# A change to a kernel

A Trainium2 kernel in raw Bass. Each change is traced through the code before it is run; then its result is given, and at the end why.

## The inputs

From the reference program:

~~~python
kernel_name = 'mk_xattn_ffn_d2_seqx_r8_1f17cd'
~~~

The reference program's inputs, by name, type and shape:

~~~text
x: float32 [8, 128, 512]
ctx_4096: float32 [8, 128, 512]
mask_1x1xSxS2_ff0: float32 [1, 1, 128, 128]
L0_xattn_Wq: float32 [512, 512]
L0_xattn_bq: float32 [512]
L0_xattn_Wk: float32 [512, 512]
L0_xattn_bk: float32 [512]
L0_ffn_W: float32 [512, 512]
L0_ffn_b: float32 [512]
L0_ffn_A: float32 [64, 512]
L0_ffn_B: float32 [512, 64]
L0_ffn_gate_w: float32 [4, 512]
L0_ffn_gate_b: float32 [4]
L1_xattn_q_proj_w: float32 [4096, 512]
L1_xattn_k_proj_w: float32 [1024, 512]
L1_xattn_v_proj_w: float32 [1024, 512]
L1_xattn_o_proj_w: float32 [512, 4096]
L1_xattn_q_norm_w: float32 [128]
L1_xattn_k_norm_w: float32 [128]
L1_ffn_gate_w: int32 [512, 1792]
L1_ffn_gate_z: int32 [4, 1792]
L1_ffn_gate_s: float32 [4, 1792]
L1_ffn_up_w: int32 [512, 1792]
L1_ffn_up_z: int32 [4, 1792]
L1_ffn_up_s: float32 [4, 1792]
L1_ffn_down_w: int32 [1792, 512]
L1_ffn_down_z: int32 [14, 512]
L1_ffn_down_s: float32 [14, 512]
~~~

## The kernel

This version passes the check below. Parts that the changes do not touch are left out, as marked.

~~~python
from contextlib import ExitStack
import concourse.bass as bass
from concourse import mybir
F32 = mybir.dt.float32
F32R = mybir.dt.float32r
I32 = mybir.dt.int32
ALU = mybir.AluOpType
ACT = mybir.ActivationFunctionType
AX_X = mybir.AxisListType.X
P = 128
T = 8
HALF = T // 2
D = 512
KT = D // P
TOK = T * P
NKV = 8
REP = 4
RANKS = (8, 16, 32, 64)
RMAX = RANKS[-1]
NR = len(RANKS)
F = 1792
UNITS = F // P
EPS = 1e-5
SCALE0 = 1.0 / float(D) ** 0.5
SCALE1 = 1.0 / float(P) ** 0.5
RING = 4
FIRST = 8
WQ0, WKEY, WFFN, WVAL = 12, 16, 24, 28
WGRP = 36
STEPS = NKV * T
DONE = T + STEPS
BODY = 2 * T
def cross_attention_ffn(nc, x, ctx, ctxT, wk0, wq0, bqk, wkey, wffn, wval, agT, bTb, gate_b, norm_w, mask,
                        wqo, ffn_w, ffn_z, up_s, gd_s, out):
    with ExitStack() as stack:
        def sb(name, shape, dt=F32):
            return stack.enter_context(nc.sbuf_tensor(name, shape, dt))
        def sem(name):
            return stack.enter_context(nc.semaphore(name))
        resid = sb("resid", [P, T, D])
# ... lines 41 to 45 left out
        sq = sb("sq", [P, D])
        norm = sb("norm", [P, 2, D])
        headT = sb("headT", [P, D])
        score = sb("score", [P, D])
        prob = sb("prob", [P, D])
        probT_hi = sb("probT_hi", [P, D], F32R)
        probT_lo = sb("probT_lo", [P, D], F32R)
# ... lines 53 to 55 left out
        vcur_lo = sb("vcur_lo", [P, P], F32R)
        ident = sb("ident", [P, P])
        mask_sb = sb("mask_sb", [P, P])
        mhalf = sb("mhalf", [P, T])
# ... lines 60 to 72 left out
        msq = sb("msq", [P, 2, REP])
        rms = sb("rms", [P, 2, REP])
        nmax = sb("nmax", [P, T])
        rsum = sb("rsum", [P, T])
        rinv = sb("rinv", [P, T])
        sc = sb("sc", [P, T, NR])
        pmax = sb("pmax", [P, T, NR])
        ind = sb("ind", [P, T, NR - 1])
        QUART = KT * TOK
        q0T = kv[:, 0:QUART].rearrange("p (m n) -> p m n", m=KT)
        k0T = kv[:, QUART:2 * QUART].rearrange("p (m n) -> p m n", m=KT)
        ctxn = kv[:, 2 * QUART:3 * QUART].rearrange("p (b n) -> p b n", b=T)
        xnT32 = kv[:, 3 * QUART:4 * QUART].rearrange("p (m n) -> p m n", m=KT)
        o = 2 * QUART
        hs = kv[:, o:o + T * RMAX].rearrange("p (b n) -> p b n", b=T)
        hmT = kv[0:RMAX + 1, o + T * RMAX:o + T * RMAX + TOK]
        o += T * RMAX + TOK
        btb_sb = kv[0:RMAX + 1, o:o + D]
        ag_sb = kv[:, o + D:o + D + KT * (RMAX + NR)].rearrange("p (m n) -> p m n", m=KT)
        keyT = kv[:, 0:2 * QUART]
        val = kv[:, 2 * QUART:4 * QUART]
        UW = 3 * D
        GATE, UP, DOWN = (slice(k * D, (k + 1) * D) for k in range(3))
        def unit_raw(par, which):
            a = par * (2 * UW + D) + which * UW
            return kv[:, a:a + (D if which == 2 else UW)]
        accT = kv[:, 2 * QUART:3 * QUART].rearrange("p (c n) -> p c n", c=KT)
        def unit_w(par, part):
            return split[:, par, part * D:(part + 1) * D]
        def unit_h(par, part):
            a = (2 * par + part) * TOK
            return split[:, 2:4, :].rearrange("p b n -> p (b n)")[:, a:a + TOK]
        def wbuf(b, part):
            return split[:, b, part * KT * D:(part + 1) * KT * D].rearrange("p (m n) -> p m n", m=KT)
        ctxT_hi = split[:, 2, :].rearrange("p (m n) -> p m n", m=KT)
        ctxT_lo = split[:, 3, :].rearrange("p (m n) -> p m n", m=KT)
        KQ_BANK = (0, 1, 2, 3, 6, 7)
        WQ_BUF, WO_BUF = (1, 2), (0, 3)
        def chunk_dst(c, part):
            if c < WQ0:
                k, h = c // 3, c % 3 - 1
                if h < 0:
                    return wbuf(0, part)[:, k, :]
                return (ctxT_hi, ctxT_lo)[part][:, k, h * D:(h + 1) * D]
            if c < WKEY:
                return wbuf(1, part)[:, c - WQ0, :]
            if c < WFFN:
                return wbuf((c - WKEY) // KT, part)[:, c % KT, :]
            if c < WVAL:
                return wbuf(0, part)[:, c - WFFN, :]
            if c < WGRP:
                return wbuf(1 - (c - WVAL) // KT, part)[:, c % KT, :]
            g, k = divmod(c - WGRP, 2 * KT)
            return wbuf((WQ_BUF if k < KT else WO_BUF)[g % 2], part)[:, k % KT, :]
        def chunk_raw(c):
            if c < FIRST:
                return kv[:, 3 * QUART + c * D:3 * QUART + (c + 1) * D]
            return raw[:, c % RING, :]
        def as32(ap):
            return ap.bitcast(F32)
        def heads(ap):
            return ap.rearrange("p (h n) -> p h n", h=REP)
        def over(col, n):
            return col.unsqueeze(2).to_broadcast([P, col.shape[1], n])
        def tile(t):
            return slice(t * P, (t + 1) * P)
        def ln_buf(k, t):
            return raw[:, t % RING, :] if k == 3 else (headT, score)[t % 2][:]
        def ln_bank(k, t):
            return bank[(4, 5, 0, 1, 4, 5, 7, 0)[t] if k == 3 else 4 + t % 2]
        LN_GROUPS = ((0, HALF), (HALF, T - 1), (T - 1, T))
        bank = [stack.enter_context(nc.psum_tensor(f"bank{i}", [P, D], F32)) for i in range(8)]
        s_first = [sem(f"first_loaded{i}") for i in range(FIRST)]
        s_raw = [sem(f"raw_loaded{i}") for i in range(RING)]
        s_x = [sem("x_loaded0"), sem("x_loaded1")]
        s_ctxn = sem("ctx_loaded")
        s_small = sem("small_loaded")
        s_lora = sem("lora_loaded")
        s_const = sem("const_ready")
        s_wqk = sem("wqk_ready")
        s_hi = sem("chunk_hi")
        s_loc = sem("ctx_chunk_lo")
        s_lo = sem("chunk_lo")
        s_st = sem("ln_stats")
        s_ag = sem("ln_mean_var")
        s_ve = sem("ln_var_eps")
        s_rstd = sem("ln_rstd")
        s_xn = sem("ln_normed")
        s_xt = sem("ln_transposed")
# ... lines 162 to 169 left out
        s_ri0 = sem("rinv0")
        s_pt0 = sem("probs0_transposed")
        s_pe0 = sem("probs0_copied")
        s_pv0 = sem("pv0")
        s_at0 = sem("attended0")
        s_ka = sem("key_product")
        s_ks = sem("key_squares")
        s_km = sem("key_meansq")
        s_kr = sem("key_rms")
        s_kn = sem("key_normed")
        s_kt = sem("key_transposed")
        s_ke = sem("key_copied")
        s_h = sem("lora_down_product")
        s_rt = sem("routing_chain")
        s_ht = sem("lora_transposed")
        s_one = sem("ones_row")
        s_he = sem("lora_copied")
        s_w = sem("ffn0_product")
        s_add = sem("resid_added")
# ... lines 189 to 201 left out
        s_ri = sem("rinv")
# ... lines 203 to 234 left out
        block = stack.enter_context(nc.Block())
        def lo_done(eng, c):
            if isinstance(c, int) and c < WQ0 and c % 3:
                eng.wait_ge(s_loc, c - c // 3)
            elif isinstance(c, int) and c < WQ0:
                eng.wait_ge(s_lo, c // 3 + 1)
            else:
                eng.wait_ge(s_lo, c - WQ0 + KT + 1)
        def at(p, k):
            return k if p is None else BODY * p + k
        def unit_at(p, k):
            return k if p is None else 2 * p + k
        gate1 = (headT, sq)
        @block.sync
        def _(sp):
            def load(c, src):
                if c >= FIRST + RING:
                    lo_done(sp, c - RING)
                sp.dma_start(chunk_raw(c), src).then_inc(s_first[c] if c < FIRST else s_raw[c % RING], 16)
            for k in range(KT):
# ... lines 255 to 257 left out
                if k in (1, 2):
                    half = slice(HALF * (k - 1), HALF * k)
                    sp.dma_start(resid[:, half, :], x[half].rearrange("b p d -> p b d")).then_inc(s_x[k - 1], 16)
            for dst, src in ((bias, bqk), (nw, norm_w), (mask_sb, mask), (gb, gate_b.to_broadcast([P, NR])),
                             (gds, gd_s)):
                sp.dma_start(dst[:], src).then_inc(s_small, 16)
            for c in range(WQ0, WGRP):
# ... lines 265 to 267 left out
                if c == WKEY - 1:
                    sp.dma_start(ctxn, ctx.rearrange("b p d -> p b d")).then_inc(s_ctxn, 16)
                if c == WFFN - 1:
                    sp.wait_ge(s_pv0, T)
                    sp.dma_start(ag_sb, agT).then_inc(s_lora, 16)
                    sp.dma_start(btb_sb, bTb).then_inc(s_lora, 16)
            for k in range(2 * KT):
                load(WGRP + k, wqo[k])
            def next_group_chunk(i, p):
                c = WGRP + T + i
                lo_done(sp, WGRP + T + at(p, i) - RING)
                sp.dma_start(raw[:, c % RING, :], wqo[T + i if p is None else BODY * p + (T + i)]).then_inc(s_raw[c % RING], 16)
            with sp.Fori(0, STEPS // BODY - 1) as p:
# ... lines 281 to 284 left out
            def load_unit(i, par):
                for which, src in ((0, ffn_w[i]), (1, ffn_z[bass.ds(i, 1), :].to_broadcast([P, UW])),
                                   (2, up_s[bass.ds(i, 1), :].to_broadcast([P, D]))):
                    dst = unit_raw(par, which)
                    sp.dma_start(dst if which == 2 else dst.bitcast(I32), src).then_inc(s_uw[par], 16)
# ... lines 290 to 297 left out
            for t in range(T):
                sp.wait_ge(s_add, DONE + t + 1)
                sp.dma_start(out[t], resid[:, t, :]).then_inc(s_out, 16)
            sp.wait_ge(s_out, 16 * T)
        @block.gpsimd
        def _(pool):
            pool.memset(ident[:], 0.0).then_inc(s_const, 1)
            pool.memset(mhalf[:], -0.5).then_inc(s_const, 1)
            pool.memset(eps[:], EPS).then_inc(s_const, 1)
            pool.wait_ge(s_const, 1)
            pool.affine_select(out=ident[:], in_=ident[:], compare_op=ALU.not_equal, fill=1.0, base=0,
                               pattern=[[-1, P]], channel_multiplier=1).then_inc(s_const, 1)
            pool.wait_ge(s_const, 4)
            def lo(c, n=None):
                pool.wait_ge(s_hi, (c if n is None else n) + 1)
                pool.tensor_tensor(chunk_dst(c, 1), chunk_raw(c), as32(chunk_dst(c, 0)),
                                   ALU.subtract).then_inc(s_lo, 1)
            def ln_rstd(k, h):
                n = 2 * k + h
                first, end = LN_GROUPS[h] if k == 3 else (HALF * h, HALF * (h + 1))
                cols, size = slice(first, end), end - first
                pool.wait_ge(s_ag, T * k + end)
                pool.tensor_tensor(veps[:, cols], mv[:, cols, 1], eps[:, 0:size], ALU.add).then_inc(s_ve, 1)
                pool.wait_ge(s_ve, n + 1)
                pool.tensor_tensor(rstd[:, cols], veps[:, cols], mhalf[:, 0:size], ALU.pow).then_inc(s_rstd, 1)
            def rms_of(par, n, s_in, s_mid, s_done):
                pool.wait_ge(s_in, n)
                pool.tensor_tensor(msq[:, par, :], ssq[:, par, :], eps[:, 0:REP], ALU.add).then_inc(s_mid, 1)
                pool.wait_ge(s_mid, n)
                pool.tensor_tensor(rms[:, par, :], msq[:, par, :], mhalf[:, 0:REP], ALU.pow).then_inc(s_done, 1)
            for k in range(2):
                lo(3 * k)
            ln_rstd(0, 0)
            lo(3 * 2)
            lo(3 * 3)
            ln_rstd(0, 1)
            for c in range(WQ0, WFFN):
                lo(c)
            ln_rstd(1, 0)
            for m in range(2 * T):
                rms_of(m % 2, m + 1, s_ks, s_km, s_kr)
                if m == 1:
                    ln_rstd(1, 1)
                if T + 1 <= m < T + 1 + KT:
                    lo(WFFN + m - (T + 1))
            for c in range(WVAL, WVAL + 2 * KT):
                lo(c)
            for h in range(2):
                ln_rstd(2, h)
            for c in range(WGRP, WGRP + KT):
                lo(c)
            def up_scale(i, p):
                n, par = unit_at(p, i), i % 2
                pool.wait_ge(s_us, n + 1)
                pool.tensor_tensor(unit_raw(par, 0)[:, UP], unit_raw(par, 1)[:, UP], unit_raw(par, 2), ALU.mult)\
                    .then_inc(s_um, 1)
            def up_lo(i, p):
                n, par = unit_at(p, i), i % 2
                pool.wait_ge(s_uh, n + 1)
                pool.tensor_tensor(unit_w(par, 2), unit_raw(par, 0)[:, UP], as32(unit_w(par, 1)), ALU.subtract)\
                    .then_inc(s_ul, 1)
            def hidden_lo(i, p, h):
                n, par = unit_at(p, i), i % 2
                pool.wait_ge(s_hh, 2 * n + h + 1)
                pool.tensor_tensor(unit_h(par, 1)[:, h * D:(h + 1) * D], norm[:, h, :],
                                   as32(unit_h(par, 0)[:, h * D:(h + 1) * D]), ALU.subtract).then_inc(s_hl, 1)
            def gate_add(i, p, h):
                g = (score, prob)[h]
                pool.wait_ge(s_g0, 2 * (2 * unit_at(p, i) + h) + 2)
                pool.tensor_tensor(g[:], g[:], gate1[h][:], ALU.add).then_inc(s_ga, 1)
            def unit(i, p):
                more = p is not None or i < UNITS - 1
                gate_add(i, p, 0)
                if i >= 1:
                    hidden_lo(i - 1, p, 1)
                if more:
                    up_scale(i + 1, p)
                gate_add(i, p, 1)
                hidden_lo(i, p, 0)
                if more:
                    up_lo(i + 1, p)
            def step(j, p):
# ... lines 380 to 382 left out
                if 0 <= j + 2 and (p is not None or j + 2 < STEPS):
                    i = j + 2
                    pool.wait_ge(s_ri, at(p, i) + 1)
                    pool.tensor_tensor(heads(prob[:]), heads(prob[:]), over(rinv[:, 0:REP], P), ALU.mult)\
                        .then_inc(s_pn, 1)
                if j == -1:
# ... lines 389 to 397 left out
            for j in range(STEPS - BODY, STEPS):
# ... lines 399 to 406 left out
                if j == STEPS - 4:
                    ln_rstd(3, 0)
            ln_rstd(3, 1)
            ln_rstd(3, 2)
            for h in range(2):
                gate_add(0, None, h)
# ... lines 413 to 421 left out
        def _(act):
            def hi(c, p=None):
                turn = (c - FIRST) // RING if p is None else (c - FIRST) // RING + p * (BODY // RING)
                if c < FIRST:
                    act.wait_ge(s_first[c], 16)
                else:
                    act.wait_ge(s_raw[c % RING], 16 * (turn + 1))
                act.activation(chunk_dst(c, 0), chunk_raw(c), ACT.Copy).then_inc(s_hi, 1)
            def ln_hi(k, t, keep=False):
                n = T * k + t
                act.wait_ge(s_xt, n + 1)
                src = ln_bank(k, t)[:].rearrange("p (m n) -> p m n", m=KT)
                if keep:
                    act.activation(xnT32[:, :, tile(t)], src, ACT.Copy)
                act.activation(xnT_hi[:, :, tile(t)], src, ACT.Copy).then_inc(s_xhi, 1)
            for c in range(WQ0):
                hi(c)
            for t in range(2):
                ln_hi(0, t)
            hi(WQ0)
            act.wait_ge(s_small, 80)
            for n in range(4 * KT):
                m, h = (n % (2 * KT)) // 2, n % 2
                is_q = n // (2 * KT)
                act.wait_ge(s_kq, n + 1)
                dst = (k0T, q0T)[is_q]
                act.activation(dst[:, m, h * D:(h + 1) * D], bank[KQ_BANK[n % 6]][:], ACT.Identity,
                               bias=bias[:, KT * (1 - is_q) + m:KT * (1 - is_q) + m + 1]).then_inc(s_kqe, 1)
                if n + 2 < T:
                    ln_hi(0, n + 2)
                if 1 <= n < KT:
                    hi(WQ0 + n)
                if 2 * KT <= n < 3 * KT:
                    hi(WKEY + n - 2 * KT)
            for c in range(WKEY + KT, WFFN):
                hi(c)
            p0 = norm[:].rearrange("p a n -> p (a n)")
            for b in range(T):
                act.wait_ge(s_nm0, b // HALF + 1)
                act.activation(p0[:, tile(b)], bank[4 + b // HALF][:, tile(b % HALF)], ACT.Exp,
                               bias=nmax[:, b:b + 1], scale=SCALE0, accum_out=rsum[:, b:b + 1]).then_inc(s_ex0, 1)
            for h in range(2):
                act.wait_ge(s_pt0, HALF * (h + 1))
                act.activation((headT, sq)[h][:], bank[6 + h][:], ACT.Copy).then_inc(s_pe0, 1)
            def squares(src, par, s_done):
                for h in range(REP):
                    done = act.activation(sq[:, tile(h)], src[:, tile(h)], ACT.Square, scale=float(P) ** -0.5,
                                          accum_out=ssq[:, par, h:h + 1])
                done.then_inc(s_done, 1)
            act.wait_ge(s_wqk, 1)
            act.wait_ge(s_pv0, T)
            for m in range(2 * T + 2):
                if m < 2 * T:
                    act.wait_ge(s_ka, m + 1)
                    if m >= 2:
                        act.wait_ge(s_kr, m - 1)
                    if m >= 1:
                        act.wait_ge(s_ks, m)
                    squares(bank[6 + m % 2], m % 2, s_ks)
                if 5 <= m < 5 + T:
                    ln_hi(1, m - 5, keep=True)
                if m >= 2:
                    n = m - 2
                    act.wait_ge(s_kt, n + 1)
                    g0 = REP * (n // T)
                    act.activation(keyT.rearrange("p (g n) -> p g n", g=NKV)[:, g0:g0 + REP, tile(n % T)],
                                   heads(bank[2 + n % 2][:]), ACT.Copy, scale=wqk[:, 0:1]).then_inc(s_ke, 1)
                if T + 1 <= m < T + 1 + KT:
                    hi(WFFN + m - (T + 1))
            for c in range(WVAL, WVAL + KT):
                if c == WVAL:
                    act.wait_ge(s_ka, 2 * T)
                hi(c)
            for h in range(2):
                act.wait_ge(s_ht, HALF * (h + 1))
                act.activation(hmT[0:RMAX, h * D:(h + 1) * D], bank[4 + h][0:RMAX, :], ACT.Copy).then_inc(s_he, 1)
            act.wait_ge(s_w, T)
            for c in range(WVAL + KT, WGRP):
                hi(c)
            def copy_values(m):
                act.wait_ge(s_v, m + 1)
                vb, t = divmod(m, T)
                act.activation(val[:, t * NKV * P + vb * D:t * NKV * P + (vb + 1) * D], bank[6 + m % 2][:],
                               ACT.Copy).then_inc(s_ve1, 1)
            for m in range(2 * T - 3):
                copy_values(m)
# ... lines 508 to 511 left out
            def step(j, p):
                def valid(k):
                    return 0 <= k and (p is not None or k < STEPS)
                if valid(j + 1):
                    i = j + 1
                    g = i // T if p is None else 2 * p + i // T
                    if i >= 1 or p is not None:
                        act.wait_ge(s_e, at(p, i))
                    act.activation(vcur_hi[:], val[:, bass.ds(g * P + (i % T) * NKV * P, P)], ACT.Copy)\
                        .then_inc(s_vh, 1)
                if valid(j + 2):
                    act.wait_ge(s_b, at(p, j + 2) + 1)
                    act.activation(headT[:], bank[1][:], ACT.Copy).then_inc(s_qt, 1)
                if valid(j + 3):
                    act.wait_ge(s_a, at(p, j + 3) + 1)
                    squares(bank[0], 0, s_sq)
                if valid(j + 1):
                    act.wait_ge(s_d, at(p, j + 1) + 1)
                    act.activation(probT_hi[:], bank[3][:], ACT.Copy).then_inc(s_pt, 1)
                if valid(j + 2):
                    i = j + 2
# ... lines 533 to 546 left out
                if valid(j + 1):
                    act.wait_ge(s_e, at(p, j + 1) + 1)
                    act.activation(aoT_hi[:], bank[6][:], ACT.Copy).then_inc(s_ah, 1)
            def up_hi(i, p):
                n, par = unit_at(p, i), i % 2
                act.wait_ge(s_um, n + 1)
                if i >= 2:
                    act.wait_ge(s_u, 2 * (n - 1))
                act.activation(unit_w(par, 1), unit_raw(par, 0)[:, UP], ACT.Copy).then_inc(s_uh, 1)
            for j in range(-3, 0):
                step(j, None)
# ... lines 558 to 571 left out
            def gate_scale(i, p, h):
                n, par = unit_at(p, i), i % 2
                if h == 0:
                    act.wait_ge(s_gs, n + 1)
                for k in range(2):
                    act.wait_ge(s_gp, KT * (2 * n + h) + k + 1)
                    if i >= 1 and k == 0:
                        act.wait_ge(s_hm, 2 * (n - 1) + h + 1)
                    if i >= 1 and k == 1:
                        act.wait_ge(s_ga, 2 * (n - 1) + h + 1)
                    act.activation((score, prob)[h][:] if k == 0 else gate1[h][:], bank[k][:], ACT.Copy,
                                   scale=gate_s[:, par, k:k + 1]).then_inc(s_g0, 1)
            def silu(i, p, h):
                n = unit_at(p, i)
                act.wait_ge(s_gc, 2 * (2 * n + h + 1))
                act.activation((score, prob)[h][:], (score, prob)[h][:], ACT.Silu).then_inc(s_si, 1)
            def gate_scales(i, p):
                act.activation(gate_s[:, i % 2, :], gds[:, bass.ds(unit_at(p, i), 1), 0:KT], ACT.Copy)\
                    .then_inc(s_gs, 1)
            def down_scales(i, p):
                act.activation(down_s[:, i % 2, :], gds[:, bass.ds(unit_at(p, i), 1), KT:2 * KT], ACT.Copy)\
                    .then_inc(s_ds, 1)
            def hidden_hi(i, p, h):
                n, par = unit_at(p, i), i % 2
                act.wait_ge(s_hm, 2 * n + h + 1)
                if i >= 2:
                    act.wait_ge(s_dn, T * (n - 2) + HALF * (h + 1))
                act.activation(unit_h(par, 0)[:, h * D:(h + 1) * D], norm[:, h, :], ACT.Copy).then_inc(s_hh, 1)
            def unit(i, p):
                gate_scale(i, p, 0)
# ... lines 602 to 632 left out
        def _(dve):
            def ln_tile_stats(t):
                dve.bn_stats(st[:, t, :], resid[:, t, :]).then_inc(s_st, 1)
            def ln_stats(k, h, first=None, end=None, done=0):
                first, end = HALF * h if first is None else first, HALF * (h + 1) if end is None else end
                for t in range(first + done, end):
                    ln_tile_stats(t)
                for t in range(first, end):
                    dve.wait_ge(s_st, T * k + t + 1)
                    dve.bn_aggr(mv[:, t, :], st[:, t, :]).then_inc(s_ag, 1)
            def ln_norm(k, t):
                n = T * k + t
                group = [h for h, (first, _) in enumerate(LN_GROUPS) if t >= first][-1] if k == 3 else t // HALF
                dve.wait_ge(s_rstd, 2 * k + group + 1)
                ring = RING if k == 3 else 2
                if n >= ring and not (k == 3 and t < ring):
                    dve.wait_ge(s_xt, n - ring + 1)
                dve.tensor_scalar(ln_buf(k, t), resid[:, t, :], mv[:, t, 0:1], rstd[:, t:t + 1],
                                  ALU.subtract, ALU.mult).then_inc(s_xn, 1)
            def ln_lo(k, t):
                n = T * k + t
                dve.wait_ge(s_xhi, n + 1)
                dve.tensor_tensor(xnT_lo[:, :, tile(t)], ln_bank(k, t)[:].rearrange("p (m n) -> p m n", m=KT),
                                  as32(xnT_hi[:, :, tile(t)]), ALU.subtract).then_inc(s_xlo, 1)
            def ctx_lo(c):
                dve.wait_ge(s_hi, c + 1)
                dve.tensor_tensor(chunk_dst(c, 1), chunk_raw(c), as32(chunk_dst(c, 0)), ALU.subtract)\
                    .then_inc(s_loc, 1)
            for k in range(KT):
                for h in range(2):
                    ctx_lo(3 * k + 1 + h)
                if k in (1, 2):
                    if k == 2:
                        ln_norm(0, 0)
                        ln_norm(0, 1)
                    dve.wait_ge(s_x[k - 1], 16)
                    ln_stats(0, k - 1)
            dve.wait_ge(s_small, 80)
            dve.tensor_tensor(wqk[:], nw[:, 0:1], nw[:, 1:2], ALU.mult).then_inc(s_wqk, 1)
            for t in range(T):
                ln_lo(0, t)
                if t + 2 < T:
                    ln_norm(0, t + 2)
            for h in range(2):
                cols = slice(HALF * h, HALF * (h + 1))
                dve.wait_ge(s_sc0, HALF * (h + 1))
                dve.tensor_reduce(rinv[:, cols], heads(bank[4 + h][:]), AX_X, ALU.max).then_inc(s_mx0, 1)
                dve.wait_ge(s_mx0, h + 1)
                dve.tensor_scalar(nmax[:, cols], rinv[:, cols], -SCALE0, None, ALU.mult).then_inc(s_nm0, 1)
            dve.wait_ge(s_nm0, 2)
            for h in range(2):
                cols = slice(HALF * h, HALF * (h + 1))
                dve.wait_ge(s_ex0, HALF * (h + 1))
                dve.reciprocal(rinv[:, cols], rsum[:, cols]).then_inc(s_ri0, 1)
            for b in range(T):
                dve.wait_ge(s_ri0, b // HALF + 1)
                dve.wait_ge(s_pv0, b + 1)
                dve.scalar_tensor_tensor(out=resid[:, b, :], in0=bank[b % 4][:], scalar=rinv[:, b:b + 1],
                                         in1=resid[:, b, :], op0=ALU.mult, op1=ALU.add).then_inc(s_at0, 1)
                if b % HALF == HALF - 1:
                    dve.wait_ge(s_at0, b + 1)
                    ln_stats(1, b // HALF)
            dve.memset(hmT[RMAX:RMAX + 1, :], 1.0).then_inc(s_one, 1)
            for m in range(2 * T + 1):
                if 3 <= m < 3 + T:
                    ln_norm(1, m - 3)
                if m >= 1:
                    n = m - 1
                    dve.wait_ge(s_kr, n + 1)
                    if n >= 2:
                        dve.wait_ge(s_kt, n - 1)
                    dve.tensor_tensor(heads(norm[:, n % 2, :]), heads(bank[6 + n % 2][:]), over(rms[:, n % 2, :], P),
                                      ALU.mult).then_inc(s_kn, 1)
                if 5 <= m < 5 + T:
                    ln_lo(1, m - 5)
            for h in range(2):
                cols = slice(HALF * h, HALF * (h + 1))
                src = bank[6 + h][:, 0:HALF * (RMAX + NR)].rearrange("p (b n) -> p b n", b=HALF)
                dve.wait_ge(s_h, HALF * (h + 1))
                dve.tensor_copy(hs[:, cols, :], src[:, :, 0:RMAX])
                dve.tensor_tensor(sc[:, cols, :], src[:, :, RMAX:RMAX + NR],
                                  gb[:].unsqueeze(1).to_broadcast([P, HALF, NR]), ALU.add).then_inc(s_rt, 1)
            dve.wait_ge(s_rt, 2)
            dve.tensor_copy(pmax[:, :, 0], sc[:, :, 0]).then_inc(s_rt, 1)
            for r in range(1, NR):
                dve.wait_ge(s_rt, 2 + r)
                dve.tensor_tensor(pmax[:, :, r], pmax[:, :, r - 1], sc[:, :, r], ALU.max).then_inc(s_rt, 1)
            dve.wait_ge(s_rt, 2 + NR)
            dve.tensor_tensor(ind[:], pmax[:, :, 0:NR - 1],
                              pmax[:, :, NR - 1:NR].to_broadcast([P, T, NR - 1]), ALU.is_lt).then_inc(s_rt, 1)
            dve.wait_ge(s_rt, 3 + NR)
            for r in range(1, NR):
                rows = slice(RANKS[r - 1], RANKS[r])
                dve.tensor_tensor(hs[:, :, rows], hs[:, :, rows],
                                  ind[:, :, r - 1:r].to_broadcast([P, T, RANKS[r] - RANKS[r - 1]]), ALU.mult)\
                    .then_inc(s_rt, 1)
            for t in range(T):
                dve.wait_ge(s_w, t + 1)
                dve.tensor_tensor(resid[:, t, :], bank[t % 4][:], resid[:, t, :], ALU.add).then_inc(s_add, 1)
                if t % HALF == HALF - 1:
                    dve.wait_ge(s_add, t + 1)
                    ln_stats(2, t // HALF)
            for t in range(T + 1):
                if t < T:
# ... lines 737 to 739 left out
            def add_out(j, p):
                dve.wait_ge(s_f, at(p, j) + 1)
                dve.tensor_tensor(resid[:, j % T, :], bank[7][:], resid[:, j % T, :], ALU.add).then_inc(s_add, 1)
            def step(j, p):
                def valid(k):
                    return 0 <= k and (p is not None or k < STEPS)
# ... lines 746 to 751 left out
                if valid(j + 2):
                    i = j + 2
                    dve.wait_ge(s_c, at(p, i) + 1)
                    dve.wait_ge(s_ex, at(p, i))
                    dve.scalar_tensor_tensor(out=heads(score[:]), in0=heads(bank[2][:]), scalar=SCALE1,
                                             in1=mask_sb[:].unsqueeze(1).to_broadcast([P, REP, P]),
                                             op0=ALU.mult, op1=ALU.add).then_inc(s_sm, 1)
                    dve.wait_ge(s_sm, at(p, i) + 1)
                    dve.tensor_reduce(nmax[:, 0:REP], heads(score[:]), AX_X, ALU.max, negate=True)\
                        .then_inc(s_mx, 1)
                if valid(j + 1):
# ... lines 763 to 769 left out
                if valid(j + 2):
                    dve.wait_ge(s_ex, at(p, j + 2) + 1)
                    dve.reciprocal(rinv[:, 0:REP], rsum[:, 0:REP]).then_inc(s_ri, 1)
                if valid(j) and (p is not None or j < STEPS - 1):
                    add_out(j, p)
# ... lines 775 to 782 left out
            def sub_up(i, p):
                n, par = unit_at(p, i), i % 2
                turn = n // 2 if p is None else p + i // 2
                dve.wait_ge(s_uw[par], 48 * (turn + 1))
                zero = unit_raw(par, 1)[:, UP]
                dve.tensor_tensor(zero, unit_raw(par, 0)[:, UP].bitcast(I32), zero.bitcast(I32), ALU.subtract)\
                    .then_inc(s_us, 1)
            def sub(par, cols, part, done):
                dve.tensor_tensor(unit_w(par, part), unit_raw(par, 0)[:, cols].bitcast(I32),
                                  unit_raw(par, 1)[:, cols].bitcast(I32), ALU.subtract).then_inc(done, 1)
            def sub_gate(i, p):
                if i >= 2:
                    dve.wait_ge(s_gp, 2 * KT * (unit_at(p, i) - 1))
                sub(i % 2, GATE, 0, s_ug)
            def sub_down(i, p):
                if i >= 2:
                    dve.wait_ge(s_dn, T * (unit_at(p, i) - 1))
                sub(i % 2, DOWN, 3, s_ud)
# ... lines 801 to 820 left out
            def gate_sum(i, p, h, k):
                n, par = unit_at(p, i), i % 2
                g = (score, prob)[h]
                dve.wait_ge(s_gp, KT * (2 * n + h) + k + 1)
                if k == 2:
                    dve.wait_ge(s_ga, 2 * n + h + 1)
                else:
                    dve.wait_ge(s_gc, 2 * (2 * n + h) + 1)
                dve.scalar_tensor_tensor(out=g[:], in0=bank[k][:], scalar=gate_s[:, par, k:k + 1], in1=g[:],
                                         op0=ALU.mult, op1=ALU.add).then_inc(s_gc, 1)
            def hidden_up(i, p, h):
                n = unit_at(p, i)
                dve.wait_ge(s_si, 2 * n + h + 1)
                dve.wait_ge(s_u, 2 * n + h + 1)
                if i >= 1:
                    dve.wait_ge(s_hl, 2 * (n - 1) + h + 1)
                dve.tensor_tensor(norm[:, h, :], (score, prob)[h][:], bank[6 + h][:], ALU.mult).then_inc(s_hm, 1)
            def add_down(i, p, h, c):
                if i < 0:
                    return
                n, dst, scale = unit_at(p, i), accT[:, c, h * D:(h + 1) * D], down_s[:, i % 2, c:c + 1]
                if h == 0 and c == 0:
                    dve.wait_ge(s_ds, n + 1)
                dve.wait_ge(s_dn, T * n + HALF * h + c + 1)
                if i == 0 and p is None:
                    dve.tensor_scalar(dst, bank[4 + c % 2][:], scale, None, ALU.mult).then_inc(s_acc, 1)
                else:
                    dve.scalar_tensor_tensor(out=dst, in0=bank[4 + c % 2][:], scalar=scale, in1=dst,
                                             op0=ALU.mult, op1=ALU.add).then_inc(s_acc, 1)
            def unit(i, p):
                sub_down(i, p)
# ... lines 852 to 892 left out
            for t in range(T):
                dve.wait_ge(s_ot, t + 1)
                dve.tensor_tensor(resid[:, t, :], bank[t % 4][:], resid[:, t, :], ALU.add).then_inc(s_add, 1)
        @block.tensor
        def _(pe):
            def three(dst, l_hi, l_lo, r_hi, r_lo, first, last):
                pe.matmul(dst, l_hi, r_hi, start=first, stop=False)
                pe.matmul(dst, l_hi, r_lo, start=False, stop=False)
                return pe.matmul(dst, l_lo, r_hi, start=False, stop=last)
            def ln_transpose(k, t):
# ... lines 903 to 912 left out
                for m in range(KT):
                    done = pe.transpose(ln_bank(k, t)[:, tile(m)], ln_buf(k, t)[:, tile(m)], ident[:])
                done.then_inc(s_xt, 1)
            pe.wait_ge(s_const, 4)
            def kq0(n, k):
                m, h = (n % (2 * KT)) // 2, n % 2
                is_q = n // (2 * KT)
                r_hi, r_lo = ((ctxT_hi, ctxT_lo), (xnT_hi, xnT_lo))[is_q]
                done = three(bank[KQ_BANK[n % 6]][:], wbuf(is_q, 0)[:, k, tile(m)], wbuf(is_q, 1)[:, k, tile(m)],
                             r_hi[:, k, h * D:(h + 1) * D], r_lo[:, k, h * D:(h + 1) * D], k == 0, k == KT - 1)
                if k == KT - 1:
                    done.then_inc(s_kq, 1)
            for k in range(KT):
                for c in (3 * k, 3 * k + 2):
                    lo_done(pe, c)
                for n in range(6):
                    kq0(n, k)
                    if k == KT - 2 and n in (3, 5):
                        ln_transpose(0, n // 4)
                    if k == KT - 1:
                        ln_transpose(0, n + 2)
            for n in range(6, 4 * KT):
                if n == 2 * KT:
                    lo_done(pe, WKEY - 1)
                    pe.wait_ge(s_xlo, T)
                pe.wait_ge(s_kqe, n - 5)
                for k in range(KT):
                    kq0(n, k)
            pe.wait_ge(s_kqe, 4 * KT)
            for b in range(T):
                for m in range(KT):
                    done = pe.matmul(bank[4 + b // HALF][:, tile(b % HALF)], q0T[:, m, tile(b)], k0T[:, m, tile(b)],
                                     start=(m == 0), stop=(m == KT - 1))
                done.then_inc(s_sc0, 1)
            p0 = norm[:].rearrange("p a n -> p (a n)")
            for b in range(T):
                pe.wait_ge(s_ex0, b + 1)
                pe.transpose(bank[6 + b // HALF][:, tile(b % HALF)], p0[:, tile(b)], ident[:]).then_inc(s_pt0, 1)
            pe.wait_ge(s_ctxn, 16)
            for b in range(T):
                pe.wait_ge(s_pe0, b // HALF + 1)
                if b >= 4:
                    pe.wait_ge(s_at0, b - 3)
                pe.matmul(bank[b % 4][:], (headT, sq)[b // HALF][:, tile(b % HALF)], ctxn[:, b, :],
                          start=True, stop=True).then_inc(s_pv0, 1)
            def dense(t):
                for k in range(KT):
                    three(bank[t % 4][:], xnT_hi[:, k, tile(t)], xnT_lo[:, k, tile(t)],
                          wbuf(0, 0)[:, k, :], wbuf(0, 1)[:, k, :], k == 0, False)
            for m in range(2 * T + 2):
                if m < 2 * T:
                    kb, t = divmod(m, T)
                    if t == 0:
                        lo_done(pe, WKEY + KT * (kb + 1) - 1)
                    if m >= 2:
                        pe.wait_ge(s_kn, m - 1)
                    for k in range(KT):
                        done = three(bank[6 + m % 2][:], ctxT_hi[:, k, tile(t)], ctxT_lo[:, k, tile(t)],
                                     wbuf(kb, 0)[:, k, :], wbuf(kb, 1)[:, k, :], k == 0, k == KT - 1)
                    done.then_inc(s_ka, 1)
                else:
                    if m == 2 * T:
                        lo_done(pe, WVAL - 1)
                    dense(m - 2 * T)
                if 4 <= m < 4 + T:
                    ln_transpose(1, m - 4)
                if m >= 2:
                    n = m - 2
                    if n == 0:
                        pe.wait_ge(s_at0, T)
                    pe.wait_ge(s_kn, n + 1)
                    if n >= 2:
                        pe.wait_ge(s_ke, n - 1)
                    for h in range(REP):
                        done = pe.transpose(bank[2 + n % 2][:, tile(h)], norm[:, n % 2, tile(h)], ident[:])
                    done.then_inc(s_kt, 1)
            pe.wait_ge(s_lora, 32)
            pe.wait_ge(s_xlo, 2 * T)
            for t in range(T):
                for k in range(KT):
                    c = (t % HALF) * (RMAX + NR)
                    done = pe.matmul(bank[6 + t // HALF][:, c:c + RMAX + NR], xnT32[:, k, tile(t)], ag_sb[:, k, :],
                                     start=(k == 0), stop=(k == KT - 1))
                done.then_inc(s_h, 1)
            def routed(t):
                pe.matmul(bank[t % 4][:], hmT[:, tile(t)], btb_sb, start=False, stop=True).then_inc(s_w, 1)
            pe.wait_ge(s_ke, 2 * T)
            for t in range(2, HALF):
                dense(t)
            pe.wait_ge(s_rt, 3 + NR + NR - 1)
            for t in range(T):
                pe.transpose(bank[4 + t // HALF][0:RMAX, tile(t % HALF)], hs[:, t, :], ident[:]).then_inc(s_ht, 1)
            pe.wait_ge(s_he, 2)
            pe.wait_ge(s_one, 1)
            for t in range(HALF):
                routed(t)
            for t in range(HALF, T):
                pe.wait_ge(s_add, t - HALF + 1)
                dense(t)
                routed(t)
            def values(m):
                vb, t = divmod(m, T)
                if t == 0:
                    lo_done(pe, WVAL + KT * (vb + 1) - 1)
                if m >= 2:
                    pe.wait_ge(s_ve1, m - 1)
                for k in range(KT):
                    done = three(bank[6 + m % 2][:], ctxT_hi[:, k, tile(t)], ctxT_lo[:, k, tile(t)],
                                 wbuf(1 - vb, 0)[:, k, :], wbuf(1 - vb, 1)[:, k, :], k == 0, k == KT - 1)
                done.then_inc(s_v, 1)
            for m in range(2 * T - 3):
                values(m)
                if 3 <= m < 3 + T:
                    ln_transpose(2, m - 3)
            pe.wait_ge(s_xlo, 3 * T)
            pe.wait_ge(s_add, T)
            def step(j, p):
                def valid(k):
                    return 0 <= k and (p is not None or k < STEPS)
                if valid(j + 2):
                    n = at(p, j + 2)
                    pe.wait_ge(s_qn, n + 1)
                    pe.wait_ge(s_qt, n)
                    for h in range(REP):
                        done = pe.transpose(bank[1][:, tile(h)], norm[:, 0, tile(h)], ident[:])
                    done.then_inc(s_b, 1)
                if valid(j + 3):
                    i = j + 3
                    n, t = at(p, i), i % T
                    if t == 0:
                        lo_done(pe, WGRP + n + KT - 1)
                    pe.wait_ge(s_qn, n)
                    b = WQ_BUF[i // T % 2]
                    for k in range(KT):
                        done = three(bank[0][:], xnT_hi[:, k, tile(t)], xnT_lo[:, k, tile(t)],
                                     wbuf(b, 0)[:, k, :], wbuf(b, 1)[:, k, :], k == 0, k == KT - 1)
                    done.then_inc(s_a, 1)
                if valid(j + 2):
# ... lines 1051 to 1055 left out
                    for h in range(REP):
                        done = pe.matmul(bank[2][:, tile(h)], headT[:, tile(h)],
                                         keyT[:, bass.ds(g * TOK + t * P, P)], start=True, stop=True)
                    done.then_inc(s_c, 1)
                if valid(j + 1):
# ... lines 1061 to 1063 left out
                    for h in range(REP):
                        done = pe.transpose(bank[3][:, tile(h)], prob[:, tile(h)], ident[:])
                    done.then_inc(s_d, 1)
                if valid(j):
                    n, t = at(p, j), j % T
                    if t == 0:
                        lo_done(pe, WGRP + n + 2 * KT - 1)
                    if j == 0 and p is not None:
                        pe.wait_ge(s_ve1, 2 * T)
# ... lines 1073 to 1112 left out
            def up(i, p, h):
                n, par = unit_at(p, i), i % 2
                if h == 0:
                    pe.wait_ge(s_ul, n + 1)
                if i >= 1:
                    pe.wait_ge(s_hm, 2 * (n - 1) + h + 1)
                for k in range(KT):
                    done = three(bank[6 + h][:], unit_w(par, 1)[:, tile(k)], unit_w(par, 2)[:, tile(k)],
                                 xnT_hi[:, k, h * D:(h + 1) * D], xnT_lo[:, k, h * D:(h + 1) * D],
                                 k == 0, k == KT - 1)
                done.then_inc(s_u, 1)
# ... lines 1124 to 1138 left out
            def unit(i, p):
                for h in range(2):
                    gate(i, p, h)
                    down(i - 1, p, h, (0, 1))
                    up(i, p, h)
                    down(i - 1, p, h, (2, 3))
# ... lines 1145 to 1170 left out
def _program(nc, shapes):
    args = {n: nc.dram_tensor(f"in_{n}_dram", s, d, kind="ExternalInput").ap() for n, s, d in shapes}
    args["out"] = nc.dram_tensor("out_0_dram", (T, P, D), F32, kind="ExternalOutput").ap()
    cross_attention_ffn(nc, **args)
# ... lines 1175 to 1179 left out
    def rows(w):
        return w.T
    def blocks(w, n):
        return w.reshape(-1, P, w.shape[1] // n, n).transpose(2, 0, 1, 3)
    def units(w):
        return w.reshape(KT, P, UNITS, P).transpose(2, 1, 0, 3).reshape(UNITS, P, D)
    def unit_rows(w):
        return w.reshape(KT, UNITS, P).transpose(1, 0, 2).reshape(UNITS, D)
# ... lines 1188 to 1219 left out
~~~

## The check

Each version is built for the chip and then run in the instruction-level simulator with its race detector on. The run must end, and the outputs must be finite and agree with the reference within bounds. A version can fail by a data race, a semaphore race, a deadlock, NaN or inf, wrong values, a read of memory that it has not written, or a refusal by the build. The simulator fills memory that was never written with NaN and refuses most reads of bytes that still belong to an earlier tile.

## Change 1, to the kernel above

~~~diff
--- before.py
+++ after.py
@@ -107,6 +107,7 @@
         ctxT_hi = split[:, 2, :].rearrange("p (m n) -> p m n", m=KT)
         ctxT_lo = split[:, 3, :].rearrange("p (m n) -> p m n", m=KT)
         KQ_BANK = (0, 1, 2, 3, 6, 7)
+        PV_BANK = (2, 3, 4, 5)
         WQ_BUF, WO_BUF = (1, 2), (0, 3)
         def chunk_dst(c, part):
             if c < WQ0:
@@ -128,6 +129,7 @@
             if c < FIRST:
                 return kv[:, 3 * QUART + c * D:3 * QUART + (c + 1) * D]
             return raw[:, c % RING, :]
+        p0T = (headT, prob)
         def as32(ap):
             return ap.bitcast(F32)
         def heads(ap):
@@ -462,14 +464,13 @@
                                bias=nmax[:, b:b + 1], scale=SCALE0, accum_out=rsum[:, b:b + 1]).then_inc(s_ex0, 1)
             for h in range(2):
                 act.wait_ge(s_pt0, HALF * (h + 1))
-                act.activation((headT, sq)[h][:], bank[6 + h][:], ACT.Copy).then_inc(s_pe0, 1)
+                act.activation(p0T[h][:], bank[h][:], ACT.Copy).then_inc(s_pe0, 1)
             def squares(src, par, s_done):
                 for h in range(REP):
                     done = act.activation(sq[:, tile(h)], src[:, tile(h)], ACT.Square, scale=float(P) ** -0.5,
                                           accum_out=ssq[:, par, h:h + 1])
                 done.then_inc(s_done, 1)
             act.wait_ge(s_wqk, 1)
-            act.wait_ge(s_pv0, T)
             for m in range(2 * T + 2):
                 if m < 2 * T:
                     act.wait_ge(s_ka, m + 1)
@@ -684,25 +685,34 @@
                 cols = slice(HALF * h, HALF * (h + 1))
                 dve.wait_ge(s_ex0, HALF * (h + 1))
                 dve.reciprocal(rinv[:, cols], rsum[:, cols]).then_inc(s_ri0, 1)
+            def key_norm(n):
+                dve.wait_ge(s_kr, n + 1)
+                if n == 0:
+                    dve.wait_ge(s_pt0, T)
+                if n >= 2:
+                    dve.wait_ge(s_kt, n - 1)
+                dve.tensor_tensor(heads(norm[:, n % 2, :]), heads(bank[6 + n % 2][:]), over(rms[:, n % 2, :], P),
+                                  ALU.mult).then_inc(s_kn, 1)
             for b in range(T):
+                if b % HALF == 0:
+                    key_norm(b // HALF)
                 dve.wait_ge(s_ri0, b // HALF + 1)
                 dve.wait_ge(s_pv0, b + 1)
-                dve.scalar_tensor_tensor(out=resid[:, b, :], in0=bank[b % 4][:], scalar=rinv[:, b:b + 1],
+                dve.scalar_tensor_tensor(out=resid[:, b, :], in0=bank[PV_BANK[b % 4]][:], scalar=rinv[:, b:b + 1],
                                          in1=resid[:, b, :], op0=ALU.mult, op1=ALU.add).then_inc(s_at0, 1)
-                if b % HALF == HALF - 1:
+                if b == HALF - 1:
                     dve.wait_ge(s_at0, b + 1)
-                    ln_stats(1, b // HALF)
-            dve.memset(hmT[RMAX:RMAX + 1, :], 1.0).then_inc(s_one, 1)
-            for m in range(2 * T + 1):
+                    ln_stats(1, 0)
+            for m in range(2, 2 * T + 1):
+                if m == 2:
+                    dve.wait_ge(s_at0, T)
+                    ln_stats(1, 1)
                 if 3 <= m < 3 + T:
                     ln_norm(1, m - 3)
-                if m >= 1:
-                    n = m - 1
-                    dve.wait_ge(s_kr, n + 1)
-                    if n >= 2:
-                        dve.wait_ge(s_kt, n - 1)
-                    dve.tensor_tensor(heads(norm[:, n % 2, :]), heads(bank[6 + n % 2][:]), over(rms[:, n % 2, :], P),
-                                      ALU.mult).then_inc(s_kn, 1)
+                if m >= 3:
+                    key_norm(m - 1)
+                if m == 3:
+                    dve.memset(hmT[RMAX:RMAX + 1, :], 1.0).then_inc(s_one, 1)
                 if 5 <= m < 5 + T:
                     ln_lo(1, m - 5)
             for h in range(2):
@@ -944,32 +954,36 @@
                     done = pe.matmul(bank[4 + b // HALF][:, tile(b % HALF)], q0T[:, m, tile(b)], k0T[:, m, tile(b)],
                                      start=(m == 0), stop=(m == KT - 1))
                 done.then_inc(s_sc0, 1)
+            def keys(m):
+                kb, t = divmod(m, T)
+                if t == 0:
+                    lo_done(pe, WKEY + KT * (kb + 1) - 1)
+                if m >= 2:
+                    pe.wait_ge(s_kn, m - 1)
+                for k in range(KT):
+                    done = three(bank[6 + m % 2][:], ctxT_hi[:, k, tile(t)], ctxT_lo[:, k, tile(t)],
+                                 wbuf(kb, 0)[:, k, :], wbuf(kb, 1)[:, k, :], k == 0, k == KT - 1)
+                done.then_inc(s_ka, 1)
+            keys(0)
             p0 = norm[:].rearrange("p a n -> p (a n)")
             for b in range(T):
                 pe.wait_ge(s_ex0, b + 1)
-                pe.transpose(bank[6 + b // HALF][:, tile(b % HALF)], p0[:, tile(b)], ident[:]).then_inc(s_pt0, 1)
+                pe.transpose(bank[b // HALF][:, tile(b % HALF)], p0[:, tile(b)], ident[:]).then_inc(s_pt0, 1)
+            keys(1)
             pe.wait_ge(s_ctxn, 16)
             for b in range(T):
                 pe.wait_ge(s_pe0, b // HALF + 1)
                 if b >= 4:
                     pe.wait_ge(s_at0, b - 3)
-                pe.matmul(bank[b % 4][:], (headT, sq)[b // HALF][:, tile(b % HALF)], ctxn[:, b, :],
+                pe.matmul(bank[PV_BANK[b % 4]][:], p0T[b // HALF][:, tile(b % HALF)], ctxn[:, b, :],
                           start=True, stop=True).then_inc(s_pv0, 1)
             def dense(t):
                 for k in range(KT):
                     three(bank[t % 4][:], xnT_hi[:, k, tile(t)], xnT_lo[:, k, tile(t)],
                           wbuf(0, 0)[:, k, :], wbuf(0, 1)[:, k, :], k == 0, False)
-            for m in range(2 * T + 2):
+            for m in range(2, 2 * T + 2):
                 if m < 2 * T:
-                    kb, t = divmod(m, T)
-                    if t == 0:
-                        lo_done(pe, WKEY + KT * (kb + 1) - 1)
-                    if m >= 2:
-                        pe.wait_ge(s_kn, m - 1)
-                    for k in range(KT):
-                        done = three(bank[6 + m % 2][:], ctxT_hi[:, k, tile(t)], ctxT_lo[:, k, tile(t)],
-                                     wbuf(kb, 0)[:, k, :], wbuf(kb, 1)[:, k, :], k == 0, k == KT - 1)
-                    done.then_inc(s_ka, 1)
+                    keys(m)
                 else:
                     if m == 2 * T:
                         lo_done(pe, WVAL - 1)
@@ -1002,10 +1016,11 @@
             pe.wait_ge(s_rt, 3 + NR + NR - 1)
             for t in range(T):
                 pe.transpose(bank[4 + t // HALF][0:RMAX, tile(t % HALF)], hs[:, t, :], ident[:]).then_inc(s_ht, 1)
-            pe.wait_ge(s_he, 2)
+            pe.wait_ge(s_he, 1)
             pe.wait_ge(s_one, 1)
             for t in range(HALF):
                 routed(t)
+            pe.wait_ge(s_he, 2)
             for t in range(HALF, T):
                 pe.wait_ge(s_add, t - HALF + 1)
                 dense(t)
~~~

### Trace

1. The hunks in order.
- Names: `PV_BANK = (2, 3, 4, 5)` and `p0T = (headT, prob)` are added.
- ACT: the transposed probabilities come from `bank[h]` (0, 1, formerly 6, 7) and go to `p0T[h]`, so `prob` replaces `sq`. The wait `s_pv0, T` before the key squares goes.
- DVE: `key_norm(n)` is factored out, with an added `s_pt0, T` wait at n = 0. `key_norm(0)` runs at b = 0 and `key_norm(1)` at b = 4. `resid` accumulates from `PV_BANK`. `ln_stats(1, 1)` moves to m == 2, the `hmT` ones row to m == 3, and the loop starts at 2.
- PE: `keys(m)` is factored out. `keys(0)` runs before the p0 transposes and `keys(1)` after them. Transposes go to banks 0, 1 and PV products to banks 2 to 5.
- PE: `s_he` is waited to 1 before `routed(0..3)` and to 2 after.
- Pool: no hunk touches it.

2. Does `keys(0)` have its weights? `lo_done(pe, 19)` gives `s_lo >= 19 - 12 + 4 + 1 = 12`. Pool issues `lo` for 0, 3, 6, 9 (4 counts) and then 12 to 19 (8 counts), which is 12. ACT's `hi(19)` sits in the kq loop at n = 11, before the exponentials. The operands `ctxT_hi`, `ctxT_lo` and `wbuf(0)` are in place. The wait can be met.

3. Is bank 6 free for `keys(0)`, and 7 for `keys(1)`? `KQ_BANK[n % 6]` gives bank 6 at n = 4, 10 and bank 7 at n = 5, 11. PE has waited `s_kqe, 4 * KT` = 16. Banks 0 and 1 were last used at n = 12 and 13, under the same wait. Closed by that wait.

4. May PV write banks 4 and 5, which hold the scores? Products b = 2 and b = 3 write there. PE has already passed `s_ex0, b + 1` up to 8 for the transposes, so every exponential has read its score. The DVE maxima precede those exponentials through `s_nm0`. No conflict between readers and writer.

5. Is `p0T` sound? ACT writes `headT` after `s_pt0, 4` and `prob` after `s_pt0, 8`; PE reads each after `s_pe0`. The last earlier reader of `headT` is a layer-0 `ln_transpose`, whose `s_xt` ACT waited for in `ln_hi(0, ...)`. Both are fp32 SBUF tensors `[P, D]`, legal as PE operands. PE waits for `s_pe0` before each product, so no read comes early.

6. Does dropping ACT's `s_pv0, T` expose anything? Squares write `sq`, no longer a PV operand, and `ssq`. Successive squares keep `act.wait_ge(s_ks, m)`, and `s_kr, m - 1` guards a reused `ssq` half. Later `keyT` copies follow `s_kt`, and PE's first key transpose waits `s_at0, T`. That removal closes.

7. Does `key_norm(0)` overwrite probabilities still being transposed? It writes `norm[:, 0, :]`, and p0 is all of `norm`. `dve.wait_ge(s_pt0, T)` covers all eight transposes, so the data order is good.

8. Can `key_norm(0)` get its semaphore? It begins `dve.wait_ge(s_kr, n + 1)`, i.e. `s_kr >= 1`. The increment is Pool's in `rms_of(0, 1, s_ks, s_km, s_kr)`. Its own inputs come: PE issues `keys(0)`, giving `s_ka` 1; ACT squares bank 6 after its two p0T copies, giving `s_ks` 1. The question is whether Pool reaches that call. Its order is:
`for c in range(WQ0, WFFN): lo(c)`
`ln_rstd(1, 0)`
`for m in range(2 * T): rms_of(...)`.
So `ln_rstd(1, 0)` stands in front of the first `rms_of`.

9. What does `ln_rstd(1, 0)` wait for? With k = 1, h = 0, `first, end` is (0, 4), and the wait is `pool.wait_ge(s_ag, T * k + end)`, i.e. 12. DVE's `ln_stats(0, 0)` and `ln_stats(0, 1)` give 4 + 4 = 8. Counts 9 to 12 come from `ln_stats(1, 0)`, which DVE now issues under `if b == HALF - 1`, at b = 3. In the changed loop `if b % HALF == 0: key_norm(b // HALF)` stands first at b = 0.

10. The cycle: DVE at b = 0 waits `s_kr >= 1`; Pool must first pass `s_ag >= 12`; `s_ag` stays at 8 until DVE passes b = 3. The Trainium skill's PSUM page calls the VectorE and GpSimdE queues strict FIFO, so neither can skip its blocked instruction. In the old code all four PV additions and `ln_stats(1, 0)` came before the first `s_kr` wait, so the order held. Timing has no influence on this cycle.

11. Could another increment release either side? `s_ag` is raised by `bn_aggr` in `ln_stats`; later layers lie behind DVE's block. `s_kr` is passed only to the key `rms_of` calls; the partly left-out Pool `step` and `unit` lie later still on Pool. The deciding lines are all printed.

12. How far do the other engines go? PE issues `keys(1)` and PV b = 0 to 3, then blocks at b = 4 on `s_at0, 1`. ACT squares m = 0 and 1, then waits for `s_ka` 3. SP eventually waits at `s_pv0, T`. None feeds the cycle, and steps 3 to 7 show no unordered access before the stop.

13. Remaining place: the split of `s_he`. `routed(0..3)` reads `hmT` columns 0 to 511, written by the h = 0 copy, which 1 covers; `s_one` covers the ones row; `routed(4..7)` follows `s_he` 2. It is sound, though never reached. The ones row at m == 3 also follows the score matmuls and precedes `s_one`'s wait.

14. Weighing: one fault, certain on every schedule. The run is forecast to stop with DVE on `s_kr >= 1` and Pool on `s_ag >= 12`, before any wrong value or race.

Verdict before the run: it deadlocks (chance of passing: 2 in 100).

### Result

The version deadlocked.

~~~text
DeadlockException: Deadlock detected!
simulate(): machine quiescent with 21 timeline(s) still parked — deadlock:
  core 0 I-1149: parked on SemWait { wait: SyncWait { sync_type: semaphore, id: 141, ant_name: Some("key_product"), wait_mode: sem_ge_imm, wait_value: Some(3), wait_reg: None }, receive_overhead_ns: 4 }
  core 0 I-2605: parked on SemWait { wait: SyncWait { sync_type: semaphore, id: 144, ant_name: Some("key_rms"), wait_mode: sem_ge_imm, wait_value: Some(1), wait_reg: None }, receive_overhead_ns: 11 }
  core 0 I-4341: parked on SemWait { wait: SyncWait { sync_type: semaphore, id: 140, ant_name: Some("attended0"), wait_mode: sem_ge_imm, wait_value: Some(1), wait_reg: None }, receive_overhead_ns: 29 }
  core 0 I-449: parked on SemWait { wait: SyncWait { sync_type: semaphore, id: 123, ant_name: Some("ln_mean_var"), wait_mode: sem_ge_imm, wait_value: Some(12), wait_reg: None }, receive_overhead_ns: 35 }
[cut]
~~~

## Trying a fix

Steps 8 to 10 found it: `key_rms` at 1 is DVE in `key_norm(0)`, `ln_mean_var` at 12 is Pool in `ln_rstd(1, 0)`. A repair must let Pool run the first `rms_of` calls before that wait; `key_product` at 3 and `attended0` at 1 only follow.

~~~diff
--- before.py
+++ after.py
@@ -336,8 +336,8 @@
             for c in range(WQ0, WFFN):
                 lo(c)
-            ln_rstd(1, 0)
             for m in range(2 * T):
                 rms_of(m % 2, m + 1, s_ks, s_km, s_kr)
                 if m == 1:
+                    ln_rstd(1, 0)
                     ln_rstd(1, 1)
                 if T + 1 <= m < T + 1 + KT:
~~~

Pool now raises `s_kr` to 2 from `s_ks` alone, so both early `key_norm` calls pass; DVE then brings `s_ag` to 12 and 16 without further help from Pool. The order of the `s_ve` and `s_rstd` counts is kept, and `ln_norm(1, 0)` needs `s_rstd` only at m == 3. The remaining risk is a race past the old stop or a wait in left-out lines such as those of `ln_transpose`; the printed bank and buffer uses look ordered. Chance of passing: 91 in 100.

The patched version passed the check.

The run confirms that the cycle is gone and that nothing behind it fails the check; the patched version was not run on a chip. The patch cures the fault and keeps every hunk. "must let Pool run the first `rms_of` calls" asks too much: one is enough, since `ln_stats(1, 0)` precedes `key_norm(1)`, so right after `rms_of` at m = 0 is another place. Nor must the repair be on Pool: DVE could issue `key_norm(0)` after `ln_stats(1, 0)` instead (not run). Given up: `ln_rstd(1, 0)` now waits behind two `rms_of` calls.

## Why change 1 failed

The deciding rule is in the code: each engine's program waits in order for an increment behind the other's wait. The Trainium skill's PSUM page calls both queues strict FIFO, so a chip would hang too (not run). Before the change Pool had the same order, but DVE finished all eight additions and both layer-1 `ln_stats` calls before its first `s_kr` wait.

The trace in hindsight. The forecast was right. Steps 8 to 10 decided it. Step 12's stops for PE and ACT are printed as well; SP's is not among the lines shown. Step 10's "all four PV additions" undercounts: the old loop `for b in range(T)` made eight additions and both `ln_stats` calls before the first `s_kr` wait. Step 13 names the score matmuls for the ones row, but `hmT` lies inside the `ctxn` quarter. The readers that matter are the PV products, closed by `dve.wait_ge(s_pv0, b + 1)` in the addition loop. Step 5 leans on `ln_transpose`, which is partly left out. The patched version settles the doubts about banks, `p0T` and `s_he` for the simulator only.

To carry over. When a wait is moved earlier on one engine, list every wait that stands before its increment on the producing engine, and check that none needs, directly or through another engine, an increment the first engine now issues after the moved wait.
